# A change to a kernel

A Trainium2 kernel in raw Bass. Each change is traced through the code before it is run; then its result is given, and at the end why.

## The inputs

From the reference program:

~~~python
kernel_name = 'mk_metaformer_d1_conv_nhwc128_2ec4f1'
~~~

The reference program's inputs, by name, type and shape:

~~~text
x: float32 [4, 32, 128, 128]
L0_conv_key_w: float32 [1, 16, 16, 9, 2]
L0_conv_key_skip_w: float32 [1, 16]
L0_conv_key_skip_b: float32 [16]
L0_conv_query_w: float32 [1, 16, 16, 9, 2]
L0_conv_query_skip_w: float32 [1, 16]
L0_conv_query_skip_b: float32 [16]
L0_conv_value_w: float32 [1, 16, 16, 9, 2]
L0_conv_value_skip_w: float32 [1, 16]
L0_conv_value_skip_b: float32 [16]
L0_conv_proj_w: float32 [16, 1, 32, 17, 2]
L0_conv_proj_skip_w: float32 [16, 1]
L0_conv_proj_skip_b: float32 [1]
L0_conv_norm1_g: float32 [1]
L0_conv_norm1_b: float32 [1]
L0_conv_attn_norm_g: float32 [1]
L0_conv_attn_norm_b: float32 [1]
L0_conv_norm2_g: float32 [1]
L0_conv_norm2_b: float32 [1]
L0_conv_mixer_w1: float32 [1, 1, 32, 17, 2]
L0_conv_mixer_skip_w1: float32 [1, 1]
L0_conv_mixer_skip_b1: float32 [1]
L0_conv_mixer_norm_g1: float32 [1]
L0_conv_mixer_norm_b1: float32 [1]
L0_conv_mixer_w2: float32 [1, 1, 32, 17, 2]
L0_conv_mixer_skip_w2: float32 [1, 1]
L0_conv_mixer_skip_b2: float32 [1]
L0_conv_mixer_norm_g2: float32 [1]
L0_conv_mixer_norm_b2: float32 [1]
L0_conv_mixer_out_g: float32 [1]
L0_conv_mixer_out_b: float32 [1]
L0_ffn_W: float32 [128, 128]
L0_ffn_V: float32 [128, 128]
L0_ffn_gamma: float32 [128]
L0_ffn_beta: float32 [128]
~~~

## The kernel

This version passes the check below. Parts that the changes do not touch are left out, as marked.

~~~python
from contextlib import ExitStack
import numpy as np
import concourse.bass as bass
from concourse import mybir
F32 = mybir.dt.float32
I32 = mybir.dt.int32
ALU = mybir.AluOpType
ACT = mybir.ActivationFunctionType
AX = mybir.AxisListType
NT, H, W = 128, 128, 128
NB, TB = 4, 32
NH, HG = 16, 4
MH, MW = 32, 16
MODES = MW * 2 * MH
LH, LW = 16, 8
NF = 65
PIX = H * W
# ... lines 18 to 28 stand in the diff
MIX_ACT = 4
LAG_LN, LAG_TR, LAG_MV, LAG_W, LAG_WX, LAG_BN = 6, 7, 8, 9, 10, 12
STEPS, BURN = 16, 8
GUESS = 0.5
Q = H // STEPS
CHUNKS = TB * Q
# ... lines 35 to 42 stand in the diff
ROW_AT = {n: (i, 1) for i, n in enumerate(SCALARS)}
for _i, _n in enumerate(["query_skip_w", "key_skip_w", "value_skip_w", "proj_skip_w"]):
    ROW_AT[_n] = (len(SCALARS) + NH * _i, NH)
# ... lines 46 to 49 left out
def constants():
    n = np.arange(128)
    def func(f, k):
# ... lines 53 to 75 stand in the diff
    basis17 = np.concatenate([cw, sw[:, 1:]], 1) / 128
    fr = np.zeros((128, 128))
    fr[:64] = np.concatenate([ch.T, -sh.T], 0)
    block = np.zeros((128, 512))
    for j in range(4):
        block[32 * j:32 * j + 16, 128 * j:128 * j + 128] = 2 * cw.T[1:17]
# ... lines 82 to 88 stand in the diff
        x += p.shape[1]
    return np.concatenate(out, 1).astype(np.float32), at
CONST, CONST_AT = constants()
def metaformer(nc, t, out):
    x_tok = t["x"].rearrange("b s h w -> (b s) h w")
    x_row = t["x"].rearrange("b s h w -> h (b s) w")
    out_row = out.rearrange("b s h w -> h (b s) w")
    ctx = ExitStack()
    with ctx:
# ... lines 98 to 101 left out
        PS = ctx.enter_context(nc.psum_tensor("PS", [128, 8, 512], F32))
        CST = sb("CST", [128, CONST.shape[1]])
        def const(name):
# ... lines 105 to 116 stand in the diff
        BIG3 = sb("BIG3", [128, PIX])
        SML = sb("SML", [128, 2624])
# ... lines 119 to 124 left out
            v = a.rearrange(" ".join(names) + " -> (" + " ".join(names) + ")") if len(names) > 1 else a
            return v.unsqueeze(0)
# ... lines 127 to 143 stand in the diff
        w_key = wcp[:, 1376:1664].rearrange("n (h w v) -> n h w v", h=LH, v=2)
        w_qry = wcp[:, 1664:1952].rearrange("n (h w v) -> n h w v", h=LH, v=2)
        wy = BIG3[0:NH, 10276:11812].rearrange("n (w k h) -> n w k h", k=3, h=MH)
        wtmp = BIG3[0:NH, 15824:16336].rearrange("n (w h) -> n w h", h=MH)
# ... lines 148 to 164 stand in the diff
        prob = BIG3[:, 512:1024].rearrange("t (n s) -> t n s", s=TB)
        stmp = BIG3[:, 1024:1536].rearrange("t (n s) -> t n s", s=TB)
        g_s = BIG3[:, 1536:1664]
        cbd = BIG3[:, 1664:1792]
# ... lines 169 to 172 left out
        smax = BIG3[:, 2112:2128]
        ssum = BIG3[:, 2128:2144]
# ... lines 175 to 181 stand in the diff
        x_mix = BIG3[:, 5632:5632 + 512 * MIX_RING].rearrange("t (k w h) -> t k w h", k=MIX_RING, h=H)
        zt = BIG3[0:64, 0:4096].rearrange("k (t p) -> k t p", p=32)
        ta1 = BIG3[:, 4096:8192].rearrange("k (g n) -> k g n", n=H)
# ... lines 185 to 201 left out
        ts = BIG3[:, 10336:11872].rearrange("t (w k h) -> t w k h", k=3, h=MH)
# ... lines 203 to 207 left out
        ln_r = SML[:, 1024:1152]
        ln_b = SML[:, 1152:1280]
        w_t = SML[:, 1280:1408]
        v_t = SML[:, 1408:1536]
# ... lines 212 to 222 left out
        def s(name):
            if name not in scn:
                scn[name] = len(scn)
                assert len(scn) <= 54
            return sc[:, scn[name]:scn[name] + 1]
        def prm(name):
            a, n = ROW_AT[name]
            return PRM[:, a:a + n]
        def modes(a):
            return a.rearrange("t (w v h) -> t w v h", v=2, h=MH)
# ... lines 233 to 238 stand in the diff
                sems[name] = sem(name)
            return sems[name]
        def bank(k):
            return PS[:, k, :]
        cx_ps = PS[:, 0:2, :].rearrange("t a n -> t (a n)")
# ... lines 244 to 250 stand in the diff
            u, j = n // 2, n % 2
# ... lines 252 to 259 left out
        def emptied(e, name, n):
            if (n + 1) // 2:
                e.wait_ge(S(name + "_act"), (n + 1) // 2)
            if n // 2:
                e.wait_ge(S(name + "_dve"), n // 2)
        def empty(e, name, n0, n1, move):
            act = e is scalar_engine
            for n in range(n0, n1):
                if (n % 2 == 0) == act:
                    e.wait_ge(S(name + "_filled"), n + 1)
# ... lines 270 to 281 stand in the diff
            return lambda e, n: copy(e, zt[:, :, 4 * n:4 * n + 4],
# ... lines 283 to 323 left out
        small = ctx.enter_context(nc.allow_non_contiguous_dma("weights' columns"))
# ... lines 325 to 335 stand in the diff
            for name, a in (("value_w", 1088), ("key_w", 1376), ("query_w", 1664)):
                sp.dma_start(wcp[:, a:a + 288], t[name].rearrange("o n h w v -> n (o h w v)")).then_inc(S("w_in"), 16)
            sp.dma_start(wcp[:, 1952:1953], t["value_skip_w"].rearrange("o n -> n o")).then_inc(S("w_in"), 16)
            sp.dma_start(wcp[:, 1953:1954], t["proj_skip_w"]).then_inc(S("w_in"), 16)
            sp.dma_start(w_t, t["W"]).then_inc(S("w_in"), 16)
# ... lines 341 to 361 stand in the diff
                    sp.wait_ge(S("xa"), g - 2)
                sp.dma_start(stage[:, g % 3, :, :],
                             x_row[:, 4 * g:4 * g + 4, :]).then_inc(S(f"stage_in{g % 3}"), 16)
            for g in range(G4):
                sp.wait_ge(S("result"), g + 1)
                sp.dma_start(out_row[:, 4 * g:4 * g + 4, :],
                             a0[:, 4 * g:4 * g + 4, :]).then_inc(S("stored"), 16)
            sp.wait_ge(S("stored"), 16 * G4)
        SMALL_IN = 10
        @block.gpsimd
        def _(pool):
            seq = [0]
            def link(ins):
                seq[0] += 1
# ... lines 376 to 392 stand in the diff
            def a(part, k):
                return w_val[:, 8 * k:8 * k + 8, 1:9, part].rearrange("n h w -> n w h")
            for part in range(2):
                link(pool.tensor_scalar(wy[:, :, 1 + part, :], b(part), wv, None, ALU.mult))
            for k, lo in enumerate(lows):
# ... lines 398 to 403 left out
                for part in range(2):
# ... lines 405 to 407 left out
                    pool.wait_ge(S("wy"), 2 * k + part + 1)
            wy_re, wy_im = wy[:, :, 1, :], wy[:, :, 2, :]
            link(pool.tensor_tensor(wy[:, :, 0, :], wy_re, wy_im, ALU.add))
# ... lines 411 to 416 stand in the diff
                        pool.wait_ge(S("mix_filled"), g + 1 - MIX_RING)
# ... lines 418 to 451 left out
        def _(pe):
            def mm(o, l, rhs, start=True, stop=True, **k):
                return pe.matmul(o, l, rhs, start=start, stop=stop, **k)
# ... lines 455 to 526 stand in the diff
                for b in range(NB):
                    tb = slice(TB * b, TB * b + TB)
                    last = mm(PS[tb, 5, :], xlow_t[:, part, tb], u[:, :, tb], n == 0, n == 3,
                              skip_group_check=True)
            last.then_inc(S("s_filled"), 1)
            def attend(hg):
                pe.wait_ge(S("prod"), HG * (hg + 1))
                for a in range(2):
                    for k in range(2):
                        for b in range(NB):
                            tb = slice(TB * b, TB * b + TB)
                            v = prod(4 * hg + b)[:, 8 * k:8 * k + 8]
                            rhs = v[:, :, 0::2, :] if a else v[:, :, 1:2, :].to_broadcast([128, 8, 2, MH])
# ... lines 540 to 551 stand in the diff
            pe.wait_ge(S("cft"), 1)
            tr(PS[:, 6, 128:256], cft)
            mm(PS[:, 6, 256:384], cft, gf).then_inc(S("k1_filled"), 1)
            for k in range(2):
                last = mm(bank(k), cft, t0[:, 512 * k:512 * k + 512])
            last.then_inc(S("cx_filled"), 1)
            attend(2).then_inc(S("prod_used"), 1)
            attend(3)
            mm(PS[0:1, 6, 0:1], ones[0:1, 0:1], ones[0:1, 0:1]).then_inc(S("y_filled"), 1)
            pe.wait_ge(S("dg"), 1)
            mm(PS[:, 6, 384:512], ones, dg).then_inc(S("bc_filled"), 1)
            def transposes(i, z3, n, zb):
                if n % 4 == 0:
                    pe.wait_ge(S(f"z3_{i}"), n // 4 + 1)
                for p in range(4 * n, 4 * n + 4):
                    part, w = p // 16, p % 16
                    last = tr(PS[0:64, zb + n % 4, 128 * (p % 4):128 * (p % 4) + 128], z3[:, w, 1 - part:3 - part, :])
                last.then_inc(S(f"zt{i}_filled"), 1)
            def rows(i, ta, tb):
# ... lines 571 to 578 left out
            for g in range(32):
# ... lines 580 to 588 left out
                if g == 3:
                    pe.wait_ge(S("kap_dg"), 1)
                    mm(PS[:, 3, 0:128], ones, dg).then_inc(S("kap_filled"), 1)
# ... lines 592 to 602 left out
            def pair(u, ta, banks, filled):
                for a in range(2):
                    for j in range(2):
                        rows = slice(64 * j, 64 * j + 64)
# ... lines 607 to 658 left out
            for i in range(G4 + LAG_W):
# ... lines 660 to 674 left out
                if g >= 0:
# ... lines 676 to 678 left out
                    mm(bank(2 + g % 2), w_t, ln_w[:, g % 2]).then_inc(S("wx_filled"), 1)
            pe.wait_ge(S("bn"), G4)
            mm(PS[:, 7, 511:512], v_t, ones[:, 0:1]).then_inc(S("v_sum_filled"), 1)
            def sweep(n, k0, j0, turns):
                for dj in range(0 if j0 == 0 else 1, 2):
                    for g in range(GR):
# ... lines 685 to 688 left out
                        mm(sums(g, dj), v_t, at(y_s, g, j0) if dj else start(g)).then_inc(S("vy"), 1)
                def turn(i):
                    for dj in range(2):
                        for g in range(GR):
                            pe.wait_ge(S("state"), i * (2 * GR) + (GR * (k0 + dj) + g + 1 - GR))
                            mm(sums(g, dj), v_t, at(y_s, g, i * 2 + (j0 + dj - 1))).then_inc(S("vy"), 1)
                turns((STEPS - j0) // 2, turn)
            def judge(p):
                pe.wait_ge(S("gap"), 1)
                tr(PS[0:1, 0, 0:128], s("gap")).then_inc(S("gap_filled"), 1)
# ... lines 699 to 707 left out
        def _(act):
# ... lines 709 to 711 left out
            def root(o, i):
# ... lines 713 to 741 stand in the diff
                last = act.activation(u_ii[:, n, :], xlow_t[:, 1, :], ACT.Copy, scale=mqn[:, n:n + 1])
            last.then_inc(S("u_act"), 1)
            load_table(ACT.Exp)
            act.wait_ge(S("s_shift"), 1)
# ... lines 746 to 751 stand in the diff
            act.wait_ge(S("cx"), 1)
            act.activation(sq_dump, cx, ACT.Square, accum_out=s("p_cx")).then_inc(S("p_cx"), 1)
            act.wait_ge(S("ma"), 1)
# ... lines 755 to 760 stand in the diff
            for g in range(32):
# ... lines 762 to 767 left out
                act.activation(a0[:, :, 4 * g:4 * g + 4],
                               PS[:, 4 + g % 4, :].rearrange("h (w t) -> h t w", w=4), ACT.Copy).then_inc(S("a0"), 1)
# ... lines 770 to 773 left out
            for i in range(G4 + LAG_M2):
                if i < G4:
                    act.wait_ge(S("u_sum"), i + 1)
                    v = four(m1, i)
                    act.activation(v, v, ACT.Gelu, bias=s("cu")).then_inc(S("m1"), 1)
# ... lines 779 to 793 left out
            for i in range(G4 + LAG_WX):
# ... lines 795 to 798 left out
                if 0 <= g < G4:
                    act.wait_ge(S("ln2_coef"), g // 4 + 1)
                    for n in range(4 * g, 4 * g + LN2_ACT[g % 2]):
                        last = act.activation(m1[:, n, :], a0[:, n, :], ACT.Identity,
                                              scale=ln_r[:, n:n + 1], bias=ln_b[:, n:n + 1])
# ... lines 804 to 818 left out
            def sweep(n, k0, j0, turns):
                for dj in range(2):
                    for g in range(GR):
                        if j0 and dj == 0:
                            act.activation(at(y_s, g, j0), wx_step[:, g, :, j0:j0 + 1, :], ACT.Sigmoid,
                                           scale=s("bs"), bias=s("bb_guess")).then_inc(S("state"), 1)
                        else:
                            act.wait_ge(S("vy_wx"), GR * (k0 + dj - 1) + g + 1)
                            act.activation(at(y_s, g, j0 + dj), sums(g, dj), ACT.Sigmoid,
                                           bias=s("bb")).then_inc(S("state"), 1)
                def turn(i):
                    for dj in range(2):
                        for g in range(GR):
                            act.wait_ge(S("vy_wx"), i * (2 * GR) + (GR * (k0 + dj - 1) + g + 1))
                            act.activation(at(y_s, g, i * 2 + (j0 + dj)), sums(g, dj),
                                           ACT.Sigmoid, bias=s("bb")).then_inc(S("state"), 1)
# ... lines 835 to 837 left out
        def _(dve):
            seq = [0]
            def link(ins):
                seq[0] += 1
                ins.then_inc(S("dve_seq"), 1)
                dve.wait_ge(S("dve_seq"), seq[0])
            TT, TS, STT = dve.tensor_tensor, dve.tensor_scalar, dve.scalar_tensor_tensor
            roots = [0]
            def ask_root(i, eps):
                TS(s("rt"), i, eps, None, ALU.add).then_inc(S("root_of"), 1)
            def inv_root(o, i, eps, times=None):
                ask_root(i, eps)
                take_root(o, times)
# ... lines 851 to 860 left out
            def ln_moments(c, src, rows, eps, keep):
                st = ln_st[:, c % 2]
                link(ln_rows(c, src, rows))
                d, m, dd, v = ln_tmp[:, 4, :], ln_tmp[:, 2 + c % 2, :], ln_tmp[:, 5, :], ln_tmp[:, 6, :]
                TT(m, st[:, :, 1], st[:, :, 4], ALU.add)
                TT(v, st[:, :, 2], st[:, :, 5], ALU.add)
                link(TT(d, st[:, :, 1], st[:, :, 4], ALU.subtract))
                TS(v, v, 1.0 / W, None, ALU.mult)
                link(STT(dd, d, 0.25, d, ALU.mult, ALU.mult))
                keep = keep[:, XR * c:XR * c + XR] if keep is not None else d
                link(TT(keep, dd, v, ALU.add))
                TS(ln_tmp[:, c % 2, :], keep, eps, None, ALU.add).then_inc(S("root_of"), 1)
            def ln_coefs(c, done):
                roots[0] += 1
                dve.wait_ge(S("root"), roots[0])
                rs, b = ln_r[:, XR * c:XR * c + XR], ln_b[:, XR * c:XR * c + XR]
                link(dve.reciprocal(rs, rs))
# ... lines 878 to 904 stand in the diff
            TT(aqk[:, 0, :], aqk[:, 0, :], wq, ALU.add)
            TT(pswv, prm("proj_skip_w"), prm("value_skip_w"), ALU.mult)
            link(TT(aqk[:, 2, :], aqk[:, 2, :], wk, ALU.add))
            for part, (p, q, op) in enumerate((((0, 2), (1, 3), ALU.add), ((0, 3), (1, 2), ALU.subtract))):
                link(TT(mqk[:, part, :], aqk[:, p[0], :], aqk[:, p[1], :], ALU.mult))
                link(TT(mqt, aqk[:, q[0], :], aqk[:, q[1], :], ALU.mult))
                link(TT(mqk[:, part, :], mqk[:, part, :], mqt, op))
# ... lines 912 to 941 stand in the diff
            TT(u_rr, mb, xb[0], ALU.mult).then_inc(S("u_dve"), 1)
            TT(u_ri, mb, xb[1], ALU.mult).then_inc(S("u_dve"), 1)
# ... lines 944 to 950 stand in the diff
                tb = slice(TB * b, TB * b + TB)
                last = TS(g_c[tb, :], PS[tb, 6, 384 + TB * b:384 + TB * b + TB], sc[tb, scn["s1"]:scn["s1"] + 1],
# ... lines 953 to 956 left out
            dve.wait_ge(S("s_filled"), 1)
            link(TT(scr, stmp, PS[:, 5, :].rearrange("t (n s) -> t n s", s=TB), ALU.add))
            link(dve.tensor_reduce(smax, scr, AX.X, ALU.max))
            TT(scr, scr, smax.unsqueeze(2).to_broadcast([128, NH, TB]), ALU.subtract).then_inc(S("s_shift"), 1)
            def products(hg, b0=0, b1=NB):
                if hg >= 2:
                    dve.wait_ge(S("prod_used"), hg - 1)
                for b in range(b0, b1):
                    TT(prod(4 * hg + b), xrep[:, b], wr[:, hg], ALU.mult).then_inc(S("prod"), 1)
# ... lines 966 to 970 left out
            TT(prob, prob, ssum.unsqueeze(2).to_broadcast([128, NH, TB]), ALU.mult).then_inc(S("prob"), 1)
# ... lines 972 to 974 left out
            link(dve.tensor_reduce(c32, stmp.rearrange("t n s -> t s n"), AX.X, ALU.add))
            for b in range(NB):
# ... lines 977 to 982 stand in the diff
            dve.wait_ge(S("k1_filled"), 1)
# ... lines 984 to 998 left out
            TS(dg, ident, s("al"), None, ALU.mult).then_inc(S("dg"), 1)
# ... lines 1000 to 1005 left out
            TS(dg, ident, s("kappa"), None, ALU.mult).then_inc(S("kap_dg"), 1)
# ... lines 1007 to 1018 left out
            dve.tensor_copy(kap, PS[:, 3, 0:NT]).then_inc(S("kap"), 1)
# ... lines 1020 to 1214 left out
~~~

## The check

Each version is built for the chip and then run in the instruction-level simulator with its race detector on. The run must end, and the outputs must be finite and agree with the reference within bounds. A version can fail by a data race, a semaphore race, a deadlock, NaN or inf, wrong values, a read of memory that it has not written, or a refusal by the build. The simulator fills memory that was never written with NaN and refuses most reads of bytes that still belong to an earlier tile. The race detector takes semaphore waits and drains, with what follows from them, as order. Queue order serves between TensorE's matmuls and transposes, except in the row-tile case below; on another engine it does not order a compute instruction's write after an earlier compute instruction's read, whatever the distance. It also counts as data races, when nothing orders them, two engines on one PSUM bank and 32-partition quadrant, reads included; two matmuls from different row tiles of one tiling mode into one bank and quadrant; and two Pool instructions in which different Q7 cores both read or both write the same 16 partitions, the cores being counted from each operand's start partition. A wait on an engine's compute instruction covers its earlier compute instructions. Most reads of SBUF or PSUM bytes last written under another tensor's name are refused, padding included.

## Change 1, to the kernel above

~~~diff
--- before.py
+++ after.py
@@ -18,11 +18,11 @@
 LN_C_EPS, EPS = 1e-6, 1e-5
 XC = 8
 XR = H // XC
-LN_DVE, LN_POOL = 4, 6
+LN_POOL = 9
 G4 = NT // 4
 P2_T = 12
-P1_MOVE = 122
 P2_MOVE = 128
+P1_T, P1_MOVE = 7, 122
 LN2_ACT = (4, 3)
 LAG_P2, LAG_M2 = 5, 7
 MIX_RING = 5
@@ -35,8 +35,7 @@
 GR = NB
 TOL = 1e-5
 FUNCS = [("c", 0), ("c", 32)] + [("c", k) for k in range(1, 32)] + [("s", k) for k in range(1, 33)]
-COS = {k: i for i, (f, k) in enumerate(FUNCS) if f == "c"}
-SIN = {k: i for i, (f, k) in enumerate(FUNCS) if f == "s"}
+ROWS = [("c", k) for k in range(33)] + [("s", k) for k in range(1, 33)]
 SCALARS = ["norm1_g", "attn_norm_g", "attn_norm_b", "norm2_g", "norm2_b", "mixer_norm_g1",
            "mixer_norm_b1", "mixer_norm_g2", "mixer_out_g", "mixer_out_b", "mixer_skip_w1",
            "mixer_skip_b1", "mixer_skip_w2"]
@@ -53,23 +52,28 @@
         a = 2 * np.pi * n * k / 128
         return np.cos(a) if f == "c" else np.sin(a)
     half = np.array([2 ** -0.5 if f == "c" and k in (0, 32) else 1 for f, k in FUNCS])
-    basis = np.stack([func(f, k) for f, k in FUNCS], 1) / 128 * half
-    g = np.zeros((128, 64))
-    for k in range(32):
-        g[:, k] = func("c", k) * (1 if k == 0 else 2 ** 0.5)
-    for k in range(1, 32):
-        g[:, 31 + k] = func("s", k) * 2 ** 0.5
-    g = g * 8 / 128
-    gram = g * 2 ** 0.5
+    basis = np.stack([func(f, k) * (2 ** -0.5 if (f, k) == ("c", 0) else 1) for f, k in ROWS], 1) / 128
+    gram = np.stack([func(f, k) for f, k in FUNCS[:64]], 1) / 128 * half[:64] * 16
     edge = np.zeros((128, 2, 64))
     for i, (f, k) in enumerate(FUNCS[:64]):
         edge[:, 0, i] = func(f, k) * half[i]
         edge[:, 1, i] = {"c": 1, "s": -1}[f] * func("s" if f == "c" else "c", k) * half[i]
-    edge = edge.reshape(128, 128) / 128 * (8 / 128 * 2 ** 0.5)
+    edge = edge.reshape(128, 128) / 128 * (8 * 2 ** 0.5)
     h = np.concatenate([np.arange(16), np.arange(-16, 0)])
     ah = 2 * np.pi * np.outer(n, h) / 128
     ch, sh = np.cos(ah), np.sin(ah)
-    row_modes = np.concatenate([ch, -sh, -sh, -ch], 1) / 128
+    modes = np.zeros((2, 64, 2, 2, 16))
+    for w in range(1, 17):
+        c, sn = FUNCS.index(("c", w)), FUNCS.index(("s", w))
+        modes[0, c, :, 0, w - 1] = 1
+        modes[0, sn, :, 1, w - 1] = -1
+        modes[1, sn, :, 0, w - 1] = -1, 1
+        modes[1, c, :, 1, w - 1] = -1, 1
+    modes = modes.reshape(128, 64) / 16
+    modes0 = np.zeros((128, 32))
+    modes0[:64] = modes[:64, :32] * 2 ** 0.5
+    fold = np.zeros((128, 32))
+    fold[np.arange(128), np.arange(128) % 32] = 1
     aw = 2 * np.pi * np.outer(n, np.arange(17)) / 128
     cw, sw = np.cos(aw), np.sin(aw)
     col_modes = np.concatenate([cw, -sw, -sw, -cw, sw, cw], 1) / 128
@@ -82,7 +86,7 @@
         block[32 * j + 16:32 * j + 32, 128 * j:128 * j + 128] = 2 * sw.T[1:17]
     at, out, x = {}, [], 0
     for name, p in (("ident", np.eye(128)), ("basis", basis), ("gram", gram), ("edge", edge),
-                    ("row_modes", row_modes), ("col_modes", col_modes), ("basis17", basis17),
+                    ("modes", modes), ("modes0", modes0), ("fold", fold), ("col_modes", col_modes), ("basis17", basis17),
                     ("fr", fr), ("block", block), ("ones", np.ones((128, 128)))):
         at[name] = (x, p.shape[1])
         out.append(p)
@@ -105,12 +109,12 @@
             a, n = CONST_AT[name]
             return CST[:, a:a + n]
         ident, basis, gram_fn, edge_fn = const("ident"), const("basis"), const("gram"), const("edge")
-        row_modes, col_modes, basis17 = const("row_modes"), const("col_modes"), const("basis17")
+        modes_fn, modes0_fn, fold = const("modes"), const("modes0"), const("fold")
+        col_modes, basis17 = const("col_modes"), const("basis17")
         def const_on(name, n):
             a = CONST_AT[name][0]
             return CST[:, a:a + n]
-        basis17_on = const_on("basis17", P2_MOVE)
-        basis_on = const_on("basis", P1_MOVE)
+        basis17_on, basis_on = const_on("basis17", P2_MOVE), const_on("basis", P1_MOVE)
         fr, block_w, ones = const("fr"), const("block"), const("ones")
         BIG1 = sb("BIG1", [128, PIX])
         BIG2 = sb("BIG2", [128, PIX])
@@ -127,17 +131,13 @@
         x_t = BIG1[:, :].rearrange("t (h w) -> t h w", w=W)
         m1 = BIG1[:, :].rearrange("h (t w) -> h t w", w=W)
         y_s = BIG1[:, :].rearrange("d (q j t) -> d q j t", q=Q, t=NT)
-        x_w = BIG2[:, :].rearrange("w (h t) -> w h t", t=NT)
+        u_rr, u_ri, u_ir, u_ii = [BIG1[:, 2048 * k:2048 * k + 2048].rearrange("m (n t) -> m n t", t=NT)
+                                  for k in range(4)]
+        x_h = BIG2[:, :].rearrange("h (t w) -> h t w", w=W)
         a0 = BIG2[:, :].rearrange("h (t w) -> h t w", w=W)
-        rx = BIG2[:, 0:4096].rearrange("f (j t) -> f j t", t=NT)
-        u_rr = BIG2[:, 4096:6144].rearrange("m (n t) -> m n t", t=NT)
-        u_ri = BIG2[:, 6144:8192].rearrange("m (n t) -> m n t", t=NT)
-        u_ir = BIG2[:, 8192:10240].rearrange("m (n t) -> m n t", t=NT)
-        u_ii = BIG3[:, 2144:4192].rearrange("m (n t) -> m n t", t=NT)
-        wr = BIG2[:, 10240:16384].rearrange("p (g w k h) -> p g w k h", g=4, k=3, h=MH)
-        row_var = BIG3[:, 2816:2944]
-        vr = BIG3[:, 2944:3072]
-        p1 = BIG3[:, 0:NF * NT].rearrange("h (f t) -> h f t", t=NT)
+        wr = BIG2[:, 0:6144].rearrange("p (g w k h) -> p g w k h", g=4, k=3, h=MH)
+        rx = BIG2[:, 8192:12288].rearrange("f (j t) -> f j t", t=NT)
+        rs = BIG3[:, 0:NF * NT].rearrange("w (f t) -> w f t", t=NT)
         wcp = BIG3[0:NH, 8320:8320 + 1088 + 3 * 288 + 2]
         w_proj = wcp[:, 0:1088].rearrange("n (h w v) -> n h w v", h=MH, v=2)
         w_val = wcp[:, 1088:1376].rearrange("n (h w v) -> n h w v", h=LH, v=2)
@@ -148,17 +148,17 @@
         aqk = BIG3[:, 12352:12416].rearrange("m (k n) -> m k n", n=NH)
         mqk = BIG3[:, 12320:12352].rearrange("m (k n) -> m k n", n=NH)
         wqk = BIG3[:, 12288:12304]
-        qk_c = BIG3[0:NH, 7600:8112].rearrange("n (k w h) -> n k w h", k=4, h=LH)
+        qk_c = SML[0:NH, 0:512].rearrange("n (k w h) -> n k w h", k=4, h=LH)
         mqt = BIG3[:, 11940:11956]
         mqn = BIG3[:, 11956:11972]
         xlow = SML[:, 0:256].rearrange("t (v w h) -> t v w h", v=2, w=LW)
         xlow_t = SML[:, 256:512].rearrange("m (v t) -> m v t", v=2)
         edge_t = SML[0:64, 512:640]
+        gx = SML[:, 640:768]
+        row_var = SML[:, 1600:1728]
         pswv = BIG3[:, 12304:12320]
         PRM = BIG3[:, 12544:12544 + ROW_N]
         gf = BIG3[:, 12416:12544]
-        row_sum = BIG3[:, 14800:15312].rearrange("w (k t) -> w k t", t=NT)
-        edge_x = BIG3[:, 11972:12228].rearrange("w (k t) -> w k t", t=NT)
         t0 = BIG3[:, 14800:15824]
         prob_t = BIG3[:, 15824:16336].rearrange("p (g t) -> p g t", g=4)
         scr = BIG3[:, 0:512].rearrange("t (n s) -> t n s", s=TB)
@@ -175,7 +175,8 @@
         cx = BIG3[:, 14800:15824]
         sq_dump = BIG3[:, 0:1024]
         xrep = BIG3[:, 4192:10336].rearrange("p (b w k h) -> p b w k h", b=4, k=3, h=MH)
-        PROD_AT = [(BIG2, 0), (BIG2, 1536), (BIG3, 10336), (BIG3, 2144)] + [(BIG2, 4096 + 1536 * b) for b in range(4)]
+        PROD_AT = [(BIG2, 8192), (BIG2, 9728), (BIG3, 10336), (BIG3, 2144),
+                   (BIG2, 6144), (BIG2, 11264), (BIG2, 12800), (BIG2, 14336)]
         def prod(n):
             tile, a = PROD_AT[n % 8]
             return tile[:, a:a + 1536].rearrange("p (w k h) -> p w k h", k=3, h=MH)
@@ -233,6 +234,8 @@
         z3_1 = BIG3[:, 4096:5632].rearrange("t (w k h) -> t w k h", k=3, h=MH)
         z3_2 = BIG3[:, 9216:10752].rearrange("t (w k h) -> t w k h", k=3, h=MH)
         wy_rows = nc.dram_tensor("wy_rows", [NH, 3 * MW * MH], F32).ap()
+        xn_tok = nc.dram_tensor("xn_rows", [NT, H, W], F32).ap()
+        xn_row = xn_tok.rearrange("t h w -> h t w")
         sems = {}
         def S(name):
             if name not in sems:
@@ -244,7 +247,7 @@
         y_ps = PS[:, 2:4, :].rearrange("t a n -> t (a n)")
         modes_ps = PS[:, 4:6, :].rearrange("t a n -> t (a n)")
         LN2_DVE = np.cumsum([LN2_ACT[g % 2] < 4 for g in range(G4)]).tolist()
-        P1_N = [min(7, NT - 7 * g) for g in range((NT + 6) // 7)]
+        P1_N = [min(P1_T, NT - P1_T * g) for g in range((NT + P1_T - 1) // P1_T)]
         P2_N = [min(P2_T, NT - P2_T * g) for g in range((NT + P2_T - 1) // P2_T)]
         X1_AT = {k: ((k - 1) // 7, 68 * ((k - 1) % 7)) for k in range(1, 16)} | {0: (2, 68), 16: (2, 102)}
         def four(x, n):
@@ -270,12 +273,15 @@
                     move(e, n).then_inc(S(name + ("_act" if act else "_dve")), 1)
         def copy(e, o, i):
             return e.activation(o, i, ACT.Copy) if e is scalar_engine else e.tensor_copy(o, i)
-        def move_col(e, n):
-            return copy(e, x_w[:, 4 * n:4 * n + 4, :].rearrange("w h t -> w (h t)"), bank(n % 4))
-        def move_p1(e, n):
+        def move_rs(e, n):
             k = P1_N[n]
-            return copy(e, p1[:, :, 7 * n:7 * n + k],
-                        PS[:, n % 4, 0:NF * k].rearrange("h (t f) -> h f t", f=NF))
+            return copy(e, rs[:, :, P1_T * n:P1_T * n + k],
+                        PS[:, n % 4, 0:NF * k].rearrange("w (t f) -> w f t", f=NF))
+        def mode_parts():
+            v = PS[:, 4:6, :].rearrange("t a (k s v w) -> t s w v (a k)", k=8, s=2, v=2)
+            yield slice(0, 16), v[:, 0]
+            yield slice(31, 16, -1), v[:, 1, :, :, 1:16]
+            yield slice(16, 17), v[:, 1, :, :, 0:1]
         def move_rx(e, n):
             return copy(e, rx[:, 4 * n:4 * n + 4, :].rearrange("f j t -> f (j t)"), bank(n % 4))
         def move_zt(base):
@@ -325,11 +331,12 @@
         block = ctx.enter_context(nc.Block())
         @block.sync
         def _(sp):
-            sp.dma_start(ident, t["const"][:, 0:128]).then_inc(S("ident_in"), 16)
+            n = CONST_AT["edge"][0]
+            sp.dma_start(CST[:, 0:n], t["const"][:, 0:n]).then_inc(S("basis_in"), 16)
             for c in range(XC):
-                rows = slice(XR * c, XR * c + XR)
-                sp.dma_start(x_t[:, rows, :], x_tok[:, rows, :]).then_inc(S(f"x_in{c}"), 16)
-            sp.dma_start(CST[:, 128:], t["const"][:, 128:]).then_inc(S("const_in"), 16)
+                tokens = slice(XR * c, XR * c + XR)
+                sp.dma_start(x_h[:, tokens, :], x_row[:, tokens, :]).then_inc(S(f"x_in{c}"), 16)
+            sp.dma_start(CST[:, n:], t["const"][:, n:]).then_inc(S("const_in"), 16)
             for name, (a, n) in ROW_AT.items():
                 sp.dma_start(PRM[:, a:a + n], flat(t[name]).to_broadcast([128, n])).then_inc(S("prm"), 16)
             sp.dma_start(wcp[:, 0:1088], t["proj_w"].rearrange("n o h w v -> n (o h w v)")).then_inc(S("w_in"), 16)
@@ -341,21 +348,34 @@
             sp.dma_start(v_t, t["V"]).then_inc(S("w_in"), 16)
             sp.dma_start(s("gamma"), t["gamma"].unsqueeze(1)).then_inc(S("w_in"), 16)
             sp.dma_start(s("beta"), t["beta"].unsqueeze(1)).then_inc(S("w_in"), 16)
+            for c in range(XC):
+                sp.wait_ge(S("ln_act"), c + 1)
+                sp.wait_ge(S("ln_pool"), c + 1)
+                tokens = slice(XR * c, XR * c + XR)
+                sp.dma_start(xn_row[:, tokens, :], x_h[:, tokens, :]).then_inc(S(f"xn_out{c}"), 16)
             sp.wait_ge(S("wy3"), 2)
             sp.dma_start(wy_rows, wy.rearrange("n w k h -> n (w k h)")).then_inc(S("wy_out"), 16)
             sp.wait_ge(S("wy_out"), 16)
-            sp.wait_ge(S("p1_filled"), len(P1_N))
-            sp.wait_ge(S("edge_x"), 1)
+            for c in range(3):
+                sp.wait_ge(S(f"xn_out{c}"), 16)
+            sp.wait_ge(S("gram"), 2)
             for hg in range(NH // HG):
                 for n in range(HG):
                     sp.dma_start(wr[TB * n:TB * n + TB, hg].rearrange("s w k h -> s (w k h)"),
                                  wy_rows[HG * hg + n:HG * hg + n + 1, :].to_broadcast([TB, 3 * MW * MH])).then_inc(S("rep"), 16)
             sp.wait_ge(S("ts"), 3)
             sp.wait_ge(S("rx_filled"), 8)
+            sp.wait_ge(S("edge_t_filled"), 1)
             for b in range(NB):
                 for n in range(HG):
                     sp.dma_start(xrep[TB * n:TB * n + TB, b].rearrange("s w k h -> s (w k h)"),
                                  ts[TB * b:TB * b + TB].rearrange("t w k h -> t (w k h)")).then_inc(S("rep"), 16)
+            sp.wait_ge(S("s_filled"), 1)
+            for c in range(XC):
+                sp.wait_ge(S(f"xn_out{c}"), 16)
+            for c in range(XC):
+                rows = slice(XR * c, XR * c + XR)
+                sp.dma_start(x_t[:, rows, :], xn_tok[:, rows, :]).then_inc(S("xt_in"), 16)
             sp.wait_ge(S("ma"), 1)
             for g in range(G4):
                 if g >= 3:
@@ -376,17 +396,19 @@
                 ins.then_inc(S("pool_seq"), 1)
                 pool.wait_ge(S("pool_seq"), seq[0])
             for c in range(XC):
+                if c == XC - 2:
+                    pool.wait_ge(S("w_in"), 16 * SMALL_IN)
+                    for k, (wt, part) in enumerate(((w_qry, 0), (w_qry, 1), (w_key, 0), (w_key, 1))):
+                        last = pool.tensor_copy(qk_c[:, k, :, :], wt[:, :, 1:9, part].rearrange("n h w -> n w h"))
+                    last.then_inc(S("qk_c"), 1)
                 pool.wait_ge(S("ln_coef"), c + 1)
-                for row in range(XR * c + LN_DVE, XR * c + LN_DVE + LN_POOL):
-                    last = pool.tensor_scalar(x_t[:, row, :], x_t[:, row, :], ln_r[:, row:row + 1],
-                                              ln_b[:, row:row + 1], ALU.mult, ALU.add)
+                for n in range(XR * c, XR * c + LN_POOL):
+                    last = pool.tensor_scalar(x_h[:, n, :], x_h[:, n, :], ln_r[:, n:n + 1],
+                                              ln_b[:, n:n + 1], ALU.mult, ALU.add)
                 last.then_inc(S("ln_pool"), 1)
-            pool.wait_ge(S("w_in"), 16 * SMALL_IN)
+            pool.memset(gf, 0.0).then_inc(S("gf_zero"), 1)
             wv, ps = wcp[:, 1952:1953], wcp[:, 1953:1954]
             lows = [slice(0, 8), slice(24, 32)]
-            for k, (wt, part) in enumerate(((w_qry, 0), (w_qry, 1), (w_key, 0), (w_key, 1))):
-                last = pool.tensor_copy(qk_c[:, k, :, :], wt[:, :, 1:9, part].rearrange("n h w -> n w h"))
-            last.then_inc(S("qk_c"), 1)
             def b(part, lo=None, w=MW):
                 v = w_proj[:, :, 1:1 + w, part] if lo is None else w_proj[:, lo, 1:1 + w, part]
                 return v.rearrange("n h w -> n w h")
@@ -411,6 +433,7 @@
             pool.tensor_scalar(wy[:, :, 0, :], wy[:, :, 0, :], -1.0, None, ALU.mult).then_inc(S("wy3"), 1)
             pool.tensor_tensor(wy_im, wy_im, wy_re, ALU.subtract).then_inc(S("wy3"), 1)
             pool.wait_ge(S("prod"), NH)
+            pool.wait_ge(S("xt_in"), 16 * XC)
             for g in range(32):
                 if g % MIX_ACT != MIX_ACT - 1:
                     if g >= MIX_RING:
@@ -455,72 +478,70 @@
             def tr(o, i):
                 n = i.partition_size() if callable(i.partition_size) else i.partition_size
                 return pe.matmul(o, i, ident[0:n, 0:n], is_transpose=True, start=True, stop=True)
-            def gram(n):
-                emptied(pe, "col", n + 1)
-                for h in range(4 * n, 4 * n + 4):
-                    last = mm(PS[:, 7, 0:128], x_w[:, h, :], x_w[:, h, :], h == 0, h == H - 1)
-                return last
-            pe.wait_ge(S("ident_in"), 16)
+            def gram(b, q0, q1):
+                tb = slice(TB * b, TB * b + TB)
+                for q in range(q0, q1):
+                    for j in range(4):
+                        v = x_h[:, tb, 4 * q + j]
+                        last = mm(PS[TB * j:TB * j + TB, 7, tb], v, v, q == 0, q == W // 4 - 1, skip_group_check=True)
+                if q1 == W // 4:
+                    last.then_inc(S("gram"), 1)
+            pe.wait_ge(S("basis_in"), 16)
             for c in range(XC):
                 pe.wait_ge(S("ln_act"), c + 1)
-                pe.wait_ge(S("ln_dve"), c + 1)
                 pe.wait_ge(S("ln_pool"), c + 1)
-                for n in range(4 * c, 4 * c + 4):
-                    if n >= 4:
-                        emptied(pe, "col", n - 3)
-                    for h in range(4 * n, 4 * n + 4):
-                        last = tr(PS[:, n % 4, 128 * (h % 4):128 * (h % 4) + 128], x_t[:, h, :])
-                    last.then_inc(S("col_filled"), 1)
-                    if n >= 4:
-                        gram(n - 4)
-            pe.wait_ge(S("w_in"), 16 * SMALL_IN)
-            pe.wait_ge(S("prm"), 16 * len(ROW_AT))
-            pe.wait_ge(S("qk_c"), 1)
-            for k in range(4):
-                tr(PS[:, 4, 16 * k:16 * k + 16], qk_c[:, k, :, :])
-            tr(PS[:, 5, 0:128], w_t)
-            tr(PS[:, 5, 128:256], v_t).then_inc(S("wt_filled"), 1)
-            for n in range(28, 31):
-                gram(n)
-            gram(31).then_inc(S("gf_filled"), 1)
+                for n in range(XR * c, XR * c + XR):
+                    g, j = n // P1_T, n % P1_T
+                    if j == 0 and g >= 4:
+                        pe.wait_ge(S("rs"), g - 3)
+                    last = mm(PS[:, g % 4, NF * j:NF * j + P1_MOVE], x_h[:, n, :], basis_on)
+                    if j == P1_N[g] - 1:
+                        last.then_inc(S("rs_filled"), 1)
+                if c >= 2:
+                    gram((c - 2) // 2, 16 * (c % 2), 16 * (c % 2) + 16)
+                if c == XC - 2:
+                    pe.wait_ge(S("w_in"), 16 * SMALL_IN)
+                    pe.wait_ge(S("qk_c"), 1)
+                    for k in range(4):
+                        tr(PS[:, 4, 16 * k:16 * k + 16], qk_c[:, k, :, :])
+                    tr(PS[:, 5, 0:128], w_t)
+                    tr(PS[:, 5, 128:256], v_t).then_inc(S("wt_filled"), 1)
             pe.wait_ge(S("const_in"), 16)
-            for g, k in enumerate(P1_N):
-                if g >= 4:
-                    emptied(pe, "p1", g - 3)
-                for j in range(k):
-                    last = mm(PS[:, g % 4, NF * j:NF * j + P1_MOVE], x_w[:, :, 7 * g + j], basis_on)
-                last.then_inc(S("p1_filled"), 1)
-            emptied(pe, "p1", len(P1_N))
-            pe.wait_ge(S("edge_x"), 1)
-            for k in range(2):
-                last = mm(PS[0:64, 6, 256:384], edge_fn[:, 64 * k:64 * k + 64], edge_x[:, k, :], k == 0, k == 1)
-            last.then_inc(S("edge_t_filled"), 1)
-            pe.wait_ge(S("wt"), 1)
-            for w in range(1, 17):
-                o = PS[:, 4 + (w - 1) // 8, 64 * ((w - 1) % 8):64 * ((w - 1) % 8) + 64]
-                mm(o, p1[:, COS[w], :], row_modes[:, 0:64], True, False)
-                last = mm(o, p1[:, SIN[w], :], row_modes[:, 64:128], False, True)
-            last.then_inc(S("modes_filled"), 1)
+            pe.wait_ge(S("vr"), 1)
+            mm(PS[:, 6, 0:1], row_var, ones[:, 0:1]).then_inc(S("v0_filled"), 1)
+            pe.wait_ge(S("rs"), len(P1_N))
             for j in range(8):
                 if j >= 4:
                     emptied(pe, "rx", j - 3)
                 for half in range(2):
                     o = PS[64 * half:64 * half + 64, j % 4, :]
                     f = 32 * half + 4 * j
-                    last = mm(o, gram_fn, p1[:, f:f + 4, :])
+                    last = mm(o, gram_fn, rs[:, f:f + 4, :])
                 last.then_inc(S("rx_filled"), 1)
-                if j == 4:
-                    pe.wait_ge(S("xlow"), 1)
-                    tr(PS[:, 4, 0:128], xlow[:, 0, :, :])
-                    tr(PS[:, 4, 128:256], xlow[:, 1, :, :]).then_inc(S("xlow_filled"), 1)
+            for k in range(2):
+                last = mm(PS[0:64, 6, 384:512], edge_fn[:, 64 * k:64 * k + 64], rs[:, 32 * k + 32, :], k == 0, k == 1)
+            last.then_inc(S("edge_t_filled"), 1)
+            pe.wait_ge(S("wt"), 1)
             emptied(pe, "rx", 8)
-            pe.wait_ge(S("gf"), 1)
-            for j in range(32):
-                mm(PS[:, 7, 0:128], rx[:, j, :], rx[:, j, :], j == 0, False)
+            mm(PS[:, 4, 0:32], rx[0:64, 0, :], modes0_fn[0:64, :])
+            mm(PS[:, 4, 32:64], rx[:, 16, :], modes_fn[:, 32:64])
+            for k in range(1, 16):
+                last = mm(PS[:, 4 + k // 8, 64 * (k % 8):64 * (k % 8) + 64], rx[:, k, :], modes_fn)
+            last.then_inc(S("modes_filled"), 1)
+            def low_gram(j0, j1):
+                for j in range(j0, j1):
+                    f = rx[0:64 if j == 0 else 128, j, :]
+                    mm(PS[:, 7, 128:256], f, f, j == 0, False)
+            low_gram(0, 14)
+            pe.wait_ge(S("xlow"), 1)
+            tr(PS[:, 6, 0:128], xlow[:, 0, :, :])
+            tr(PS[:, 6, 128:256], xlow[:, 1, :, :]).then_inc(S("xlow_filled"), 1)
+            low_gram(14, 32)
             pe.wait_ge(S("edge_t"), 1)
-            mm(PS[:, 7, 0:128], edge_t, edge_t, False, True).then_inc(S("g_filled"), 1)
+            mm(PS[:, 7, 128:256], edge_t, edge_t, False, True).then_inc(S("g_filled"), 1)
             pe.wait_ge(S("g_s"), 1)
             tr(PS[:, 6, 384:512], g_s).then_inc(S("g_t_filled"), 1)
+            pe.wait_ge(S("t0"), 1)
             pe.wait_ge(S("u_dve"), 3)
             pe.wait_ge(S("u_act"), 1)
             for n, (part, u) in enumerate(((0, u_rr), (1, u_ri), (1, u_ir), (0, u_ii))):
@@ -540,12 +561,19 @@
                             last = mm(PS[tb, 2 + k, :], prob_t[:, hg, tb], rhs, hg == 0 and a == 0,
                                       hg == 3 and a == 1, skip_group_check=True)
                 return last
+            gram(3, 0, 32)
             pe.wait_ge(S("prob"), 1)
             for k in range(4):
                 last = tr(PS[:, 4, 128 * k:128 * k + 128], prob[:, 4 * k:4 * k + 4, :])
             last.then_inc(S("pt_filled"), 1)
             pe.wait_ge(S("prob_t"), 1)
+            pe.wait_ge(S("gx"), 1)
+            for b in range(NB):
+                tb = slice(TB * b, TB * b + TB)
+                last = mm(PS[tb, 6, 256:288], fold, gx[:, tb])
+            last.then_inc(S("gf_filled"), 1)
             attend(0).then_inc(S("prod_used"), 1)
+            pe.wait_ge(S("gf"), 1)
             pe.wait_ge(S("cbd"), 1)
             tr(PS[:, 6, 0:128], cbd).then_inc(S("c_filled"), 1)
             attend(1).then_inc(S("prod_used"), 1)
@@ -713,29 +741,40 @@
                 roots[0] += 1
                 act.wait_ge(S("root_of"), roots[0])
                 act.activation(o, i, ACT.Sqrt).then_inc(S("root"), 1)
+            def spectra(c):
+                for n in range(len(P1_N)):
+                    if (P1_T * n + P1_N[n] - 1) // XR == c:
+                        act.wait_ge(S("rs_filled"), n + 1)
+                        move_rs(act, n).then_inc(S("rs"), 1)
             for c in range(XC):
                 root(ln_r[:, XR * c:XR * c + XR], ln_tmp[:, c % 2, :])
+                act.wait_ge(S("ln_coef"), c + 1)
+                for n in range(XR * c + LN_POOL, XR * c + XR):
+                    last = act.activation(x_h[:, n, :], x_h[:, n, :], ACT.Identity,
+                                          scale=ln_r[:, n:n + 1], bias=ln_b[:, n:n + 1])
+                last.then_inc(S("ln_act"), 1)
                 if c:
-                    empty(act, "col", 4 * c - 4, 4 * c, move_col)
-                act.wait_ge(S("ln_coef"), c + 1)
-                for row in range(XR * c + LN_DVE + LN_POOL, XR * c + XR):
-                    last = act.activation(x_t[:, row, :], x_t[:, row, :], ACT.Identity,
-                                          scale=ln_r[:, row:row + 1], bias=ln_b[:, row:row + 1])
-                last.then_inc(S("ln_act"), 1)
-            empty(act, "col", 4 * XC - 4, 4 * XC, move_col)
+                    spectra(c - 1)
             act.wait_ge(S("wt_filled"), 1)
             act.activation(aqk.rearrange("m k n -> m (k n)"), PS[:, 4, 0:64], ACT.Copy)
             act.activation(w_t, PS[:, 5, 0:128], ACT.Copy)
             act.activation(v_t, PS[:, 5, 128:256], ACT.Copy).then_inc(S("wt"), 1)
+            spectra(XC - 1)
             root(s("s1"), s("rt"))
+            for c in (4, 5):
+                act.wait_ge(S(f"xn_out{c}"), 16)
+            act.wait_ge(S("gram"), 3)
+            empty(act, "rx", 0, 8, move_rx)
             act.wait_ge(S("s1"), 1)
-            empty(act, "p1", 0, len(P1_N), move_p1)
-            act.wait_ge(S("t0"), 1)
             act.wait_ge(S("wy_out"), 16)
+            act.wait_ge(S("modes_filled"), 1)
             for part in range(2):
-                act.activation(ts[:, :, 2 - 2 * part, :], modes(modes_ps)[:, :, part, :], ACT.Copy,
-                               scale=s("s1")).then_inc(S("ts"), 1)
-            empty(act, "rx", 0, 8, move_rx)
+                for h, v in mode_parts():
+                    last = act.activation(ts[:, :, 2 - 2 * part, h], v[:, :, part], ACT.Copy, scale=s("s1"))
+                last.then_inc(S("ts"), 1)
+            for h, v in mode_parts():
+                last = act.activation(modes(t0)[:, :, :, h], v, ACT.Copy)
+            last.then_inc(S("t0"), 1)
             act.wait_ge(S("m_low"), 1)
             act.wait_ge(S("rx_filled"), 8)
             for n in range(NH):
@@ -746,6 +785,14 @@
             act.activation(prob, scr, ACT.Exp).then_inc(S("s_exp"), 1)
             act.wait_ge(S("pt_filled"), 1)
             act.activation(prob_t.rearrange("p g t -> p (g t)"), bank(4), ACT.Copy).then_inc(S("prob_t"), 1)
+            act.wait_ge(S("gram"), 4)
+            act.activation(gx, PS[:, 7, 0:NT], ACT.Copy).then_inc(S("gx"), 1)
+            act.wait_ge(S("gf_filled"), 1)
+            act.wait_ge(S("gf_zero"), 1)
+            for b in range(NB):
+                tb = slice(TB * b, TB * b + TB)
+                last = act.activation(gf[tb, tb], PS[tb, 6, 256:288], ACT.Copy)
+            last.then_inc(S("gf"), 1)
             load_table(ACT.Sqrt)
             act.wait_ge(S("cx_filled"), 1)
             act.activation(cx, cx_ps, ACT.Copy).then_inc(S("cx"), 1)
@@ -755,6 +802,7 @@
             act.activation(ztmp, ma, ACT.Square, accum_out=s("p_ma")).then_inc(S("p_ma"), 1)
             def mix_columns(g):
                 act.activation(x_mix[:, g % MIX_RING], columns(g), ACT.Copy).then_inc(S("x_mix_act"), 1)
+            act.wait_ge(S("xt_in"), 16 * XC)
             mix_columns(MIX_ACT - 1)
             root(s("al"), s("rt"))
             root(s("rm"), s("rt"))
@@ -878,27 +926,14 @@
                 STT(b, ln_tmp[:, 2 + c % 2, :], -0.5, rs, ALU.mult, ALU.mult).then_inc(S(done), 1)
                 dve.wait_ge(S(done), c + 1)
             dve.wait_ge(S("x_in0"), 16)
-            ln_moments(0, x_t, range(XR), LN_C_EPS, row_var)
+            ln_moments(0, x_h, range(XR), LN_C_EPS, row_var)
             for c in range(XC):
                 if c + 1 < XC:
                     dve.wait_ge(S(f"x_in{c + 1}"), 16)
-                    ln_moments(c + 1, x_t, range(XR), LN_C_EPS, row_var)
+                    ln_moments(c + 1, x_h, range(XR), LN_C_EPS, row_var)
                 ln_coefs(c, "ln_coef")
-                for row in range(XR * c, XR * c + LN_DVE):
-                    last = TS(x_t[:, row, :], x_t[:, row, :], ln_r[:, row:row + 1], ln_b[:, row:row + 1], ALU.mult, ALU.add)
-                last.then_inc(S("ln_dve"), 1)
-                if c:
-                    empty(dve, "col", 4 * c - 4, 4 * c, move_col)
-            empty(dve, "col", 4 * XC - 4, 4 * XC, move_col)
-            link(TT(vr, row_var, ln_r, ALU.mult))
-            link(TT(vr, vr, ln_r, ALU.mult))
-            link(dve.tensor_reduce(s("v0"), vr, AX.X, ALU.add))
-            link(TS(s("v0"), s("v0"), 1.0 / H, None, ALU.mult))
-            dve.wait_ge(S("prm"), 16 * len(ROW_AT))
-            inv_root(s("s1"), s("v0"), EPS, prm("norm1_g"))
-            dve.tensor_copy(s("x0"), s("s1")).then_inc(S("s1"), 1)
-            dve.wait_ge(S("gf_filled"), 1)
-            dve.tensor_copy(gf, PS[:, 7, 0:NT]).then_inc(S("gf"), 1)
+            link(TT(row_var, row_var, ln_r, ALU.mult))
+            TT(row_var, row_var, ln_r, ALU.mult).then_inc(S("vr"), 1)
             dve.wait_ge(S("wt"), 1)
             wq, wk = prm("query_skip_w"), prm("key_skip_w")
             TT(wqk, wq, wk, ALU.mult)
@@ -912,30 +947,25 @@
             link(TT(mqk[:, 0, :], mqk[:, 0, :], wqk, ALU.subtract))
             link(TS(mqk[:, :, :], mqk[:, :, :], 128.0, None, ALU.mult))
             link(TS(mqn, mqk[:, 1, :], -1.0, None, ALU.mult))
-            emptied(dve, "col", 32)
-            for k in range(8):
-                empty(dve, "p1", 2 * k, 2 * k + 2, move_p1)
-                half = slice(64 * (k % 2), 64 * (k % 2) + 64)
-                last = dve.tensor_reduce(row_sum[:, k // 2, half], x_w[:, k // 2::4, half].rearrange("w h t -> w t h"),
-                                         AX.X, ALU.add)
-            link(last)
-            TT(edge_x[:, 0, :], row_sum[:, 0, :], row_sum[:, 2, :], ALU.subtract)
-            TT(edge_x[:, 1, :], row_sum[:, 1, :], row_sum[:, 3, :], ALU.subtract).then_inc(S("edge_x"), 1)
-            empty(dve, "p1", 16, len(P1_N), move_p1)
-            dve.wait_ge(S("modes_filled"), 1)
-            dve.tensor_copy(t0, modes_ps).then_inc(S("t0"), 1)
+            dve.wait_ge(S("v0_filled"), 1)
+            link(TS(s("v0"), PS[:, 6, 0:1], 1.0 / H, None, ALU.mult))
+            dve.wait_ge(S("prm"), 16 * len(ROW_AT))
+            inv_root(s("s1"), s("v0"), EPS, prm("norm1_g"))
+            dve.tensor_copy(s("x0"), s("s1")).then_inc(S("s1"), 1)
+            for c in (4, 5):
+                dve.wait_ge(S(f"xn_out{c}"), 16)
+            dve.wait_ge(S("gram"), 3)
+            empty(dve, "rx", 0, 8, move_rx)
+            dve.wait_ge(S("edge_t_filled"), 1)
+            dve.tensor_copy(edge_t, PS[0:64, 6, 384:512]).then_inc(S("edge_t"), 1)
             dve.wait_ge(S("ts"), 2)
             for part in range(2):
                 for k, lo in enumerate((slice(0, 8), slice(24, 32))):
                     last = dve.tensor_copy(xlow[:, part, :, 8 * k:8 * k + 8], ts[:, 0:LW, 2 - 2 * part, lo])
             last.then_inc(S("xlow"), 1)
             TT(ts[:, :, 1, :], ts[:, :, 0, :], ts[:, :, 2, :], ALU.add).then_inc(S("ts"), 1)
-            empty(dve, "rx", 0, 4, move_rx)
             dve.wait_ge(S("xlow_filled"), 1)
-            dve.tensor_copy(xlow_t.rearrange("m v t -> m (v t)"), PS[:, 4, 0:256]).then_inc(S("m_low"), 1)
-            empty(dve, "rx", 4, 8, move_rx)
-            dve.wait_ge(S("edge_t_filled"), 1)
-            dve.tensor_copy(edge_t, PS[0:64, 6, 256:384]).then_inc(S("edge_t"), 1)
+            dve.tensor_copy(xlow_t.rearrange("m v t -> m (v t)"), PS[:, 6, 0:256]).then_inc(S("m_low"), 1)
             dve.wait_ge(S("m_low"), 1)
             mb = mqk[:, 0, :].unsqueeze(2).to_broadcast([128, NH, NT])
             xb = [xlow_t[:, k, :].unsqueeze(1).to_broadcast([128, NH, NT]) for k in range(2)]
@@ -944,7 +974,7 @@
             mb = mqk[:, 1, :].unsqueeze(2).to_broadcast([128, NH, NT])
             TT(u_ir, mb, xb[0], ALU.mult).then_inc(S("u_dve"), 1)
             dve.wait_ge(S("g_filled"), 1)
-            TS(g_s, PS[:, 7, 0:NT], s("s1"), None, ALU.mult).then_inc(S("g_s"), 1)
+            TS(g_s, PS[:, 7, 128:128 + NT], s("s1"), None, ALU.mult).then_inc(S("g_s"), 1)
             dve.wait_ge(S("g_t_filled"), 1)
             dve.memset(cbd, 0.0)
             for b in range(NB):
@@ -977,6 +1007,9 @@
                 tb = slice(TB * b, TB * b + TB)
                 last = dve.tensor_copy(cbd[tb, tb], c32[tb, :])
             last.then_inc(S("cbd"), 1)
+            for c in (3, 6, 7):
+                dve.wait_ge(S(f"xn_out{c}"), 16)
+            dve.wait_ge(S("gram"), 4)
             products(1)
             dve.wait_ge(S("c_filled"), 1)
             STT(cft, PS[:, 6, 0:NT], s("s1"), ident, ALU.mult, ALU.add).then_inc(S("cft"), 1)
~~~

### Trace

1. Hunks in order.
- Constants: `LN_POOL` is 9, `P1_T` is 7, `ROWS` is new; basis and edge are rescaled, and gram is rewritten; `modes`, `modes0` and `fold` are added.
- Views: `x_h` is on BIG2 and the `u_*` on BIG1 0:8192. `wr` is BIG2 0:6144, `rx` is BIG2 8192:12288, `rs` is BIG3 0:8320. `qk_c`, `gx` and `row_var` are in SML, and `PROD_AT` moves.
- DRAM scratch `xn_rows`; helpers `move_rs` and `mode_parts`.
- SP: new load order, `xn_out{c}` stores, `xt_in` reloads.
- Pool: `qk_c` at c == 6, `gf_zero`, a wait on `xt_in`.
- PE: spectra in banks 0-3, blockwise gram in bank 7, v0 and edge in bank 6, modes in banks 4-5, low gram in bank 7 128:256, and `fold`.
- ACT: normalization, `rs` moves, `ts`/`t0`, `gx`/`gf`.
- DVE: shorter LN loop, `vr`, a moved `prm` wait, new `rx`/edge order, a wait before `products(1)`.

2. Constants. ident 128 + basis 65 + gram 64 gives n = 257, so the first DMA brings everything read before `const_in`. `basis_on` spans 128:250, inside it. Half 0 of `rx` holds c0..c31 and half 1 holds c32, s1..s31, so slot k pairs c_k with s_k. The c0 scale times 16/128 matches the old product. `modes0` multiplies by sqrt 2 to undo c0, and `/ 16` undoes gram. Edge reads `rs` rows 32 and 64, which are c32 and s32. The scales agree.

3. Mode placement. k = 1 goes to bank 4 at 64, k = 8 to bank 5 at 0, k = 15 to bank 5 at 448. Slot 0 takes h = 0 in 0:32 and h = -16 in 32:64. `slice(31, 16, -1)` names 31..17, 15 items for k = 1..15. The PSUM merge (a k) has steps 512 and 64 with k = 8, so it is one step. Shapes agree.

4. Could the spectra loop deadlock? Group g needs `rs` >= g-3, hence group g-4 moved, whose last token is 7g-22. If token 7g lies in chunk c, that token is below 16c-6, so it belongs to chunk c-1 or earlier. ACT moves those in `spectra(c - 1)` after `ln_act` of c. First: g = 4 starts at token 28 (chunk 1) and needs group 0 (token 6). Middle: g = 10 starts at token 70 (chunk 4) and needs group 6 (token 48, chunk 3). Last: g = 18 needs group 14 (token 104, chunk 6). The widest write is 65*6+122 = 512, exactly one bank. No cycle here.

5. Does `wr` overwrite live x_h? It covers tokens 0..47. SP waits `xn_out0..2` and `gram` >= 2; gram 2 completes at c = 5, after the PE reads of those tokens. `rx` covers tokens 64..95, and both movers wait `xn_out4`, `xn_out5` and `gram` >= 3, posted at c = 7. `products(1)` writes 6144:7680 and 11264:15872, after `for c in (3, 6, 7)` and `gram` >= 4. Closed.

6. Bank 7: `gram(3, 0, 32)` clears written bits, but the low gram has been read by then, because PE waited `g_s`. Earlier batches' data stays when only bits are cleared, as the Trainium skill's PSUM page states, and those batches need no further addition. Each j uses its own quadrant.

7. Bank 6: DVE reads v0 at column 0, then PE writes edge at 384:512. PE's j = 5 turn needs `rx_dve` >= 1, and DVE's `rx` moves follow its v0 read. `xlow` follows the edge copy. The `fold` write follows `prob_t` and `gx`, and PE waits `gf` before `tr(PS[:, 6, 0:128], cbd)`. Ordered.

8. DRAM round trip: the reloads wait every `xn_out{c}` at 16, and BIG1 is free after `s_filled`, when the u reads are done. ACT and Pool wait for 128 on `xt_in`. Where `ln_tmp`, `ln_st` and `sc` lie against `rs` and `row_var` is left out, so nothing is claimed there.

9. Removed waits. The old DVE had `dve.wait_ge(S("prm"), 16 * len(ROW_AT))` before its `wt` wait, and the old PE waited `prm` before `wt_filled`. PE's new block at c == 6 waits only `w_in` and `qk_c`. The new DVE runs `dve.wait_ge(S("wt"), 1)`, then `TT(wqk, wq, wk, ALU.mult)`, `TT(aqk[:, 0, :], aqk[:, 0, :], wq, ALU.add)` and `TT(pswv, prm("proj_skip_w"), ...)`. The `prm` wait stands below these, after `v0_filled`. Is anything else ordering PRM's DMAs before `wqk`?

10. `PRM[:, a:a + n]` is written by SP DMAs that increment only `prm`. Follow DVE's chain backwards: `wt` comes from ACT after `wt_filled`; that comes from PE after `w_in` >= 160, `qk_c`, `basis_in`, `ln_act`, `ln_pool` and `rs`. `w_in` counts exactly its own ten DMAs. Pool waits `w_in`; DVE's LN waits are on `x_in{c}`. None includes `prm`. The `w_in` DMAs are issued after the PRM ones on the same queue, but the Trainium skill's DMA page says that completion is not FIFO per issuing engine and that only a full count, not a partial one, shows a transfer's data landed. So `query_skip_w` and `key_skip_w` are read while their DMA writes are unordered with the read.

11. Could unseen lines hide a wait? The printed stretch from `dve.wait_ge(S("wt"), 1)` to the reads is continuous, and so is PE's stretch before `wt_filled`. The omitted DVE lines 851-860 sit among helper definitions before `ln_moments`. Nothing printed closes the gap.

12. Remaining: `gf` keeps only 32x32 blocks. Its printed use is `mm(PS[:, 6, 256:384], cft, gf)`, with `cft` built from block-diagonal `cbd` plus ident; the later reduction is left out. `gf_zero` is waited on before the copies.

13. Ranking: the PRM read against its DMA write is unordered on every schedule, so a detector that goes by waits should report it. In time the bytes have probably landed, so NaN or wrong values are less likely first. The forecast is a data race at `TT(wqk, wq, wk, ALU.mult)`.

Verdict before the run: it fails with a data race (chance of passing: 7 in 100).

### Result

The version passed the check. It also gave the right result on a Trainium2 chip.

## Why change 1 passed

A near version failed with a data race:

~~~text
PsumBankConflict: PSUM bank conflict (core 0): PE WRITE(PS) and the earlier Activation READ(PS) both use PSUM bank 6, partitions 0-31, and nothing orders them: the earlier instruction is Activation instruction #121 and engine PE is only synchronized with Activation instructions through #120.
Prior Instruction I-3325 : ACT Activation wait:S[gf_zero]>=1 out=[dt.float32@BIG3_set+12416:[[16384, 32], [1, 32]]] in=[dt.float32@PS_set+3328:[[4096, 32], [1, 32]], 0, 1, 0] func=ActivationFunctionType.Copy 
[cut]
~~~

From that version to this one:

~~~diff
--- before.py
+++ after.py
@@ -574,4 +574,5 @@
             last.then_inc(S("gf_filled"), 1)
             attend(0).then_inc(S("prod_used"), 1)
+            pe.wait_ge(S("gf"), 1)
             pe.wait_ge(S("cbd"), 1)
             tr(PS[:, 6, 0:128], cbd).then_inc(S("c_filled"), 1)
@@ -579,5 +580,4 @@
             pe.wait_ge(S("cft"), 1)
             tr(PS[:, 6, 128:256], cft)
-            pe.wait_ge(S("gf"), 1)
             mm(PS[:, 6, 256:384], cft, gf).then_inc(S("k1_filled"), 1)
             for k in range(2):
~~~

The tightest place is PSUM bank 6. `mm(PS[tb, 6, 256:288], fold, gx[:, tb])` fills it, the Activation engine copies it out with `act.activation(gf[tb, tb], PS[tb, 6, 256:288], ACT.Copy)`, and PE then writes other columns of it with `tr(PS[:, 6, 0:128], cbd)`. Disjoint columns do not help. By the task's check and the Trainium skill's PSUM page, two engines on one bank and 32-partition quadrant must be ordered. `cbd` comes from DVE and says nothing about the `gf` copies, so `pe.wait_ge(S("gf"), 1)` before that transpose is what orders them.

The near version kept this wait below both `tr(PS[:, 6, 0:128], cbd)` and `tr(PS[:, 6, 128:256], cft)`. Its message names an Activation read at `gf_zero`, the first of the four copies, against a PE write of PS bank 6, partitions 0-31. The PE instruction is cut off; likely it is the `cbd` transpose, the first write left unprotected.

The moved `prm` wait is harmless as well. `w_in` is waited to 160, all ten transfers, and `w_t` and `v_t` span 128 partitions, so k = 16. Each engine's increment lands only after its earlier writes, across queues, by the skill's DMA page. The PRM loads were issued before them on the same SP queue.

The trace in hindsight. The forecast was wrong. Step 10 is the faulty one: it concluded that the PRM reads "are read while their DMA writes are unordered with the read", from the statement that completion is not FIFO per issuing engine. That warning concerns a later DMA on fewer engines than the earlier one. The engine counts were never worked out. `sp.dma_start(w_t, t["W"])` covers 128 partitions, hence all 16 engines, and stands after the PRM loop. The same page says that a semaphore increment lands after every earlier write from that SDMA engine. So the full `w_in` count, waited by PE before `wt_filled`, carries the PRM data to DVE's `wt` wait. How the detector models this is not printed; its pass agrees with it.

Step 11's "Nothing printed closes the gap" and step 13's "unordered on every schedule" fall with it. Step 7 did find the real risk in bank 6 and the line that closes it, though it gave that line only half a sentence.

To carry over. When a DMA's own wait moves below its reader, work out k for the later same-queue DMAs that are still waited for in full: a later one on all 16 engines orders the earlier writes, one on fewer need not. When a PSUM bank is reused at other columns, look for a wait on the last reader of any column of it.
